# A change to a kernel

A Trainium2 kernel in Tile. Each change is traced through the code before it is run; then its result is given, and at the end why.

## The kernel

This version passes the check below. Parts that the changes do not touch are left out, as marked.

~~~python
from contextlib import ExitStack
import concourse.bass as bass
import concourse.tile as tile
from concourse import mybir
from concourse._compat import with_exitstack
F32 = mybir.dt.float32
BF16 = mybir.dt.bfloat16
I32 = mybir.dt.int32
AF = mybir.ActivationFunctionType
OP = mybir.AluOpType
AX = mybir.AxisListType
DVE = mybir.EngineType.DVE
PE = mybir.EngineType.PE
DRAM = bass.MemoryType.DRAM
PSUM = bass.MemoryType.PSUM
P = 128
D = 256
LN_EPS = 1e-5
# ... lines 19 to 25 stand in the diff
ROW_GROUP = 7
IN_RANGE = "a node tile's number, which this kernel clamps to the last tile"
NODE_BITS = 14
NODE_MASK = (1 << NODE_BITS) - 1
KEY_BIT = 1 << 29
TG16 = 16
def n_chunks(n_edges, n_tiles):
    return (n_edges + n_tiles * (P - 1)) // P
def row_bcast(ap, n):
    return bass.AP(tensor=ap.tensor, offset=ap.offset, ap=[[0, P], [1, n]])
# ... lines 36 to 39 left out
def drain(steps):
    for _ in steps:
        pass
@with_exitstack
def gnn_ffn_kernel(
# ... lines 45 to 59 left out
    ln_gamma,
    ln_beta,
# ... lines 62 to 65 left out
    edge_index,
    out,
):
    nc = tc.nc
    N = x.shape[0]
    NT = (N + P - 1) // P
# ... lines 72 to 78 stand in the diff
        return (EA * (min(N, (t + 1) * P) - t * P) + N * P - 1) // (N * P) + 1
    caps = [share(t) for t in range(NT)]
    CAP = caps[0]
    def row_len(n):
        k = 1
        while k * P < n:
            k *= 2
        return k
    LA, LB = row_len(EA), row_len(EB)
    const = ctx.enter_context(tc.tile_pool(name="const", bufs=1))
    dram = ctx.enter_context(tc.tile_pool(name="dram", bufs=1, space=DRAM))
    diff = const.tile([P, P], F32, name="diff")
    nc.gpsimd.iota(diff, pattern=[[1, P]], base=0, channel_multiplier=-1,
                   allow_small_or_imprecise_dtypes=True)
# ... lines 93 to 98 stand in the diff
    pcol_i = const.tile([P, 1], I32, name="pcol_i")
    nc.gpsimd.iota(pcol_i, pattern=[[1, 1]], base=0, channel_multiplier=1)
    ident = const.tile([P, P], F32, name="ident")
    nc.vector.tensor_scalar(ident, diff, 0.0, None, op0=OP.is_equal)
    upto = const.tile([P, P], F32, name="upto")
    nc.vector.tensor_scalar(upto, diff, 0.0, None, op0=OP.is_ge)
    follow = const.tile([P, P], F32, name="follow")
    nc.vector.tensor_scalar(follow, diff, -1.0, None, op0=OP.is_equal)
    ones = const.tile([P, P], F32, name="ones")
    nc.vector.memset(ones, 1.0)
    bound = const.tile([P, 2], I32, name="bound")
    nc.gpsimd.iota(bound, pattern=[[1, 2]], base=0, channel_multiplier=1)
    nc.vector.tensor_scalar(bound, bound, 7 + NODE_BITS, KEY_BIT, op0=OP.logical_shift_left,
                            op1=OP.bitwise_or)
    bound_f = bound.bitcast(F32)
    signs = const.tile([P, 8], F32, name="signs")
    sign_i = const.tile([P, 8], I32, name="sign_i")
    for i in range(7):
        nc.vector.tensor_scalar(sign_i[:, i : i + 1], pcol_i, 1 << i, None, op0=OP.bitwise_and)
    nc.vector.memset(sign_i[:, 7:8], 0)
    nc.vector.tensor_copy(signs, sign_i)
    nc.vector.tensor_scalar(signs, signs, 0.0, 2.0, op0=OP.is_equal, op1=OP.mult)
# ... lines 121 to 131 stand in the diff
        return dram.tile([n_edges + P * tail], F32, name=tag + "keys"), tail
    def load_keys(pool, tag, s_ap, d_ap, n_edges, shifted=False):
        C, few = divmod(n_edges, P)
        def pair(name, a, n, eng):
            t = pool.tile([P, C], I32, name=tag + name)
            eng.dma_start(t, a[0 : P * C].rearrange("(p c) -> p c", c=C))
            if not few:
                return t, None
            u = pool.tile([P, 1], I32, name=tag + name + "1")
            nc.vector.memset(u, NODE_MASK)
            eng.dma_start(u[: n - P * C], a[P * C : n][:, None])
            return t, u
        d_i = pair("d_i", d_ap, n_edges, nc.sync)
        s_i = pair("s_i", s_ap, n_edges, nc.scalar)
        n_falls = None
        if shifted:
            assert few > 1
            n_i = pair("n_i", d_ap[1:n_edges], n_edges - 1, nc.scalar)
            n_falls = prep.tile([P, 2], F32, name="n_falls")
            for j in range(2):
                nc.vector.scalar_tensor_tensor(n_i[j], d_i[j], 0, n_i[j], op0=OP.add,
                                               op1=OP.is_gt, accum_out=n_falls[:, j : j + 1])
        for d, e in zip(d_i, s_i):
            if d is not None:
                nc.vector.tensor_scalar(d, d, NODE_BITS, KEY_BIT, op0=OP.logical_shift_left,
                                        op1=OP.bitwise_or)
                nc.vector.tensor_tensor(d, d, e, op=OP.bitwise_or)
        return d_i, n_falls
    def put_keys(keys, key, n_edges):
        C, few = divmod(n_edges, P)
# ... lines 162 to 168 stand in the diff
                av = a.rearrange("p (q s r) -> p q s r", s=2, r=j)
                bv = b.rearrange("p (q s r) -> p q s r", s=2, r=j)
                lo, hi = av[:, :, 0, :], av[:, :, 1, :]
                nc.vector.tensor_tensor(bv[:, :, 0, :], lo, hi, op=OP.min)
                nc.vector.tensor_tensor(bv[:, :, 1, :], lo, hi, op=OP.max)
                return
            q = k // (2 * j)
            av = a.rearrange("p (n d q s r) -> p n d q s r", d=2, q=q, s=2, r=j)
            bv = b.rearrange("p (n d q s r) -> p n d q s r", d=2, q=q, s=2, r=j)
            for d in range(2):
                lo, hi = av[:, :, d, :, 0, :], av[:, :, d, :, 1, :]
                nc.vector.tensor_tensor(bv[:, :, d, :, d, :], lo, hi, op=OP.min)
                nc.vector.tensor_tensor(bv[:, :, d, :, 1 - d, :], lo, hi, op=OP.max)
        def turned(a, b, sign):
            for c in range(0, blocks, 4):
                n = min(4, blocks - c)
                ps = psum.tile([P, 4 * P], F32, name="sort_ps")
                for i in range(n):
                    s = slice((c + i) * P, (c + i + 1) * P)
                    nc.tensor.transpose(ps[:, i * P : (i + 1) * P], a[:, s], ident)
                w = slice(c * P, (c + n) * P)
                if sign is None:
# ... lines 191 to 196 stand in the diff
            while j:
                stage(cur, nxt, k, j, False)
                cur, nxt = nxt, cur
                yield
                j //= 2
            k *= 2
        for level in range(8):
            sign = signs[:, level : level + 1]
            if level == 0:
                nc.vector.tensor_scalar(nxt, cur, sign, None, op0=OP.mult)
                cur, nxt = nxt, cur
            else:
# ... lines 209 to 212 left out
                while j:
                    stage(cur, nxt, 1 << level, j, level == 7)
                    cur, nxt = nxt, cur
# ... lines 216 to 218 left out
                cur, nxt = nxt, cur
# ... lines 220 to 227 left out
    def starts(pool, psum, tag, keys, length):
        rows = keys[0 : P * length].rearrange("(p c) -> p c", c=length)
        first = pool.tile([P, 1], F32, name=tag + "first")
        nc.scalar.dma_start(first, rows[:, 0:1])
        ps = psum.tile([P, P], F32, name="list_ps")
        nc.tensor.transpose(ps, first.to_broadcast([P, P]), ident)
        junk = pool.tile([P, P], F32, name=tag + "junk")
        r = pool.tile([P, 4], F32, name=tag + "r")
        nc.vector.tensor_scalar(junk, ps, bound_f[:, 0:1], None, op0=OP.is_lt, op1=OP.add,
                                accum_out=r[:, 0:1])
        nc.vector.tensor_scalar(r[:, 1:2], r[:, 0:1], -1.0, 0.0, op0=OP.add, op1=OP.max)
        r_i = pool.tile([P, 1], I32, name=tag + "r_i")
        nc.vector.tensor_copy(r_i, r[:, 1:2])
        row = pool.tile([P, length], F32, name=tag + "row")
        nc.gpsimd.indirect_dma_start(
            out=row, out_offset=None, in_=rows,
            in_offset=bass.IndirectOffsetOnAxis(ap=r_i[:, 0:1], axis=0))
        below = pool.tile([P, length], BF16, name=tag + "below")
        nc.vector.tensor_scalar(below, row, bound_f[:, 0:1], None, op0=OP.is_lt, op1=OP.add,
                                accum_out=r[:, 2:3])
        start = pool.tile([P, 1], F32, name=tag + "start")
        nc.vector.scalar_tensor_tensor(start, r[:, 1:2], float(length), r[:, 2:3], op0=OP.mult,
                                       op1=OP.add)
        return start
# ... lines 252 to 256 left out
    def chunk_list(pool, psum, tag, keys, n_edges, start, begin, n_list, emit):
        ps = psum.tile([P, P], F32, name="list_ps")
# ... lines 259 to 265 left out
        nc.vector.tensor_scalar(real, pcol, float(NT), None, op0=OP.is_lt)
# ... lines 267 to 271 left out
        two = pool.tile([P, 2], F32, name=tag + "two")
# ... lines 273 to 278 left out
        for c in range(0, n_list, P):
# ... lines 280 to 288 left out
            at = pool.tile([P, 4], F32, name=tag + "at")
# ... lines 290 to 295 left out
            edges = pool.tile([P, P], F32, name=tag + "edges", bufs=2)
# ... lines 297 to 301 left out
    def moments(pool, rows, n, mv, rstd):
        for i in range(n):
            six = pool.tile([P, 6], F32, name="six")
            nc.vector.bn_stats(six, rows[:, i, :])
            nc.vector.bn_aggr(mv[:, i, :], six)
        nc.vector.tensor_scalar(rstd, mv[:, :n, 1], LN_EPS, None, op0=OP.add)
        nc.scalar.activation(rstd, rstd, AF.Sqrt)
        nc.vector.reciprocal(rstd, rstd)
    def load_x(t, g0, g1):
        if g1 * P > N:
            nc.vector.memset(t[:, : g1 - g0], 0.0)
        whole = min(g1, N // P)
        if whole > g0:
            nc.sync.dma_start(t[:, : whole - g0],
                              x[g0 * P : whole * P].rearrange("(t p) d -> p t d", p=P))
# ... lines 317 to 325 stand in the diff
    n_ov = const.tile([1, 2], I32, name="n_ov")
    nodes_cm = tc.tile_pool(name="nodes", bufs=1)
    nodes = nodes_cm.__enter__()
    a_src = nodes.tile([P, CAP, NTP], I32, name="a_src_l")
# ... lines 330 to 336 stand in the diff
    xn = xn_cm.__enter__().tile([P, NT, D], F32, name="xn")
    pre = ExitStack()
    prep = pre.enter_context(tc.tile_pool(name="prep", bufs=1))
    lps = pre.enter_context(tc.tile_pool(name="lps", bufs=2, space=PSUM))
    with tc.tile_pool(name="keysA", bufs=1) as pool:
# ... lines 342 to 351 stand in the diff
        nc.tensor.matmul(ps[:1, :1], n_falls[:, j : j + 1], ones[:, 0:1], start=(j == 0),
                         stop=(j == 1))
    falls_i = prep.tile([1, 1], I32, name="falls_i")
    nc.vector.tensor_copy(falls_i, ps[:1, :1])
    unsorted = nc.values_load(falls_i[0:1, 0:1], min_val=0, max_val=EA,
                              skip_runtime_bounds_check_because="a count of edges")
    with tc.If(unsorted > 0):
        with tc.tile_pool(name="sortA", bufs=1) as pool, tc.tile_pool(
            name="sortA_ps", bufs=2, space=PSUM
        ) as sps:
            one = pool.tile([P, LA], F32, name="a_one")
            two = pool.tile([P, LA], F32, name="a_two")
            rows = keys_a[0 : P * LA].rearrange("(p c) -> p c", p=P)
# ... lines 365 to 377 left out
    lpool = lists.enter_context(tc.tile_pool(name="lists", bufs=1))
# ... lines 379 to 381 left out
    mine = lpool.tile([P, CAP * P + 1], F32, name="mine")
# ... lines 383 to 391 left out
    ps = lps.tile([P, P], F32, name="list_ps")
# ... lines 393 to 398 left out
    KG = 512 // NTP
    for k0 in range(0, CAP, KG):
        n = min(KG, CAP - k0)
        ps = lps.tile([P, KG, NTP], F32, name="turn_ps")
# ... lines 403 to 415 left out
    LO = 16
# ... lines 417 to 424 left out
    with tc.tile_pool(name="deg", bufs=1) as pool, tc.tile_pool(
        name="deg_ps", bufs=2, space=PSUM
    ) as dps:
# ... lines 428 to 435 left out
        step = 1
# ... lines 437 to 464 left out
        ps = lps.tile([P, P], F32, name="list_ps")
        nc.tensor.transpose(ps[:, :NTP], deg_t, ident[:NTP, :NTP])
        nc.vector.tensor_scalar(dis, ps[:, :NTP], 1.0, None, op0=OP.add)
    with tc.tile_pool(name="first", bufs=2) as work:
# ... lines 469 to 482 left out
        with tc.tile_pool(name="ov", bufs=1) as pool:
# ... lines 484 to 489 left out
            def keep(c, edges, at):
                e_i = edges.bitcast(I32)
                s_i = pool.tile([P, P], I32, name="ov_s")
                nc.vector.tensor_scalar(s_i, e_i, NODE_MASK, None, op0=OP.bitwise_and)
                nc.sync.dma_start(ov_src[c : c + P], s_i)
                t_i = pool.tile([P, P], I32, name="ov_t")
                nc.vector.tensor_scalar(t_i, e_i, NODE_BITS, NODE_MASK,
                                        op0=OP.logical_shift_right, op1=OP.bitwise_and)
                nc.vector.tensor_scalar(at[:, 2:3], at[:, 0:1], float(P), None, op0=OP.mult)
                lo = pool.tile([P, P], F32, name="ov_l")
                nc.vector.tensor_scalar(lo, t_i, at[:, 2:3], None, op0=OP.subtract)
                nc.sync.dma_start(ov_lo[c : c + P], lo)
                h_i = pool.tile([P, 1], I32, name="ov_h")
                nc.vector.tensor_copy(h_i, at[:, 0:1])
                nc.sync.dma_start(ov_hi[c : c + P][:, None], h_i)
# ... lines 505 to 515 left out
    rest = nc.values_load(n_ov[0:1, 0:1], min_val=0, max_val=NCA,
                          skip_runtime_bounds_check_because="a count of chunks")
    def beyond(tag, width, psum, base, values):
        with tc.For_i(0, rest, 1) as i, tc.tile_pool(name=tag, bufs=1) as pool:
            s_i = pool.tile([P, 1], I32, name="o_s")
            nc.sync.dma_start(s_i, ov_src[bass.ds(i, 1), :].rearrange("o p -> p o"))
            lo = pool.tile([P, 1], F32, name="o_l")
# ... lines 523 to 525 left out
            oh = pool.tile([P, P], F32, name="o_oh")
# ... lines 527 to 531 left out
            h = nc.values_load(h_i[0:1, 0:1], engines=[eng], min_val=0, max_val=NT - 1,
                               skip_runtime_bounds_check_because=IN_RANGE)
            if base is None:
                a = dis[:, bass.ds(h, 1)]
                nc.vector.tensor_tensor(a, a, pm, op=OP.add)
            else:
                a = pool.tile([P, D], F32, name="o_a")
                nc.sync.dma_start(a, base[bass.ds(h, 1)].rearrange("o p d -> (o p) d"))
                nc.vector.tensor_tensor(a, a, pm, op=OP.add)
                nc.sync.dma_start(base[bass.ds(h, 1)].rearrange("o p d -> (o p) d"), a)
    with tc.tile_pool(name="od_ps", bufs=1, space=PSUM) as ops:
        beyond("od", 1, ops, None, lambda pool, s_i: ones[:, 0:1])
# ... lines 544 to 579 stand in the diff
            eng.tensor_scalar(xn[:, t, :], xn[:, t, :], dis[:, t : t + 1], None, op0=OP.mult)
        nc.sync.dma_start(tables[0][g0 * P : g1 * P].rearrange("(t p) d -> p t d", p=P),
                          xn[:, g0:g1, :])
    for g0, g1 in groups:
        nc.scalar.dma_start(bases[0][g0:g1].rearrange("t p d -> p t d"), xn[:, g0:g1, :])
    xn_cm.__exit__(None, None, None)
    with tc.tile_pool(name="gwork", bufs=3) as work, tc.tile_pool(
        name="gmsg", bufs=24
    ) as msg, tc.tile_pool(name="second", bufs=1) as spool, tc.tile_pool(
        name="sps", bufs=1, space=PSUM
    ) as sps, tc.tile_pool(name="gps_m", bufs=2, space=PSUM) as ps_m, tc.tile_pool(
        name="gps_d", bufs=2, space=PSUM
    ) as ps_d:
        for t, w in zip(Ws, (gW1, gW2, gW3)):
# ... lines 594 to 600 stand in the diff
                nc.tensor.transpose(pt[:, k, :], rows[:, k * P : (k + 1) * P], ident)
            z = work.tile([P, 2, P], F32, name="z")
            nc.scalar.copy(z, pt)
            return z
        def times(z, w, width):
            po = ps_d.tile([P, D], F32, name="po")
            for k in range(2):
                nc.tensor.matmul(po[:, :width], z[:, k, :], w[:, k, :], start=(k == 0),
                                 stop=(k == 1))
            return po
        second = second_list(spool, sps)
        def finish(layer, t, pm):
            own = work.tile([P, D], F32, name="own")
# ... lines 614 to 628 left out
            if layer < 2:
# ... lines 630 to 634 left out
                row = work.tile([P, D], F32, name="row")
# ... lines 636 to 639 left out
            xt = work.tile([P, 1, D], F32, name="xt")
# ... lines 641 to 643 left out
            mv = work.tile([P, 1, 2], F32, name="mv1")
            moments(work, xt, 1, mv, stats[:, t : t + 1, 1])
            nc.vector.tensor_copy(stats[:, t : t + 1, 0], mv[:, :, 0])
            xn = work.tile([P, D], F32, name="xn")
            nc.vector.tensor_scalar(xn, xt[:, 0], stats[:, t, 0:1], stats[:, t, 1:2],
                                    op0=OP.subtract, op1=OP.mult)
# ... lines 650 to 657 stand in the diff
                nc.gpsimd.indirect_dma_start(
                    out=m, out_offset=None, in_=tables[layer],
                    in_offset=bass.IndirectOffsetOnAxis(ap=s_i[:, 0:1], axis=0))
                return m
            beyond(f"o{layer}", D, ps_m, bases[layer], rows_of)
            steps = iter(())
            for t in range(NT):
                pm = ps_m.tile([P, D], F32, name="pm")
                for k in range(caps[t]):
                    m = msg.tile([P, D], F32, name="m")
                    nc.gpsimd.indirect_dma_start(
                        out=m, out_offset=None, in_=tables[layer],
                        in_offset=bass.IndirectOffsetOnAxis(ap=a_src[:, k, t : t + 1], axis=0))
                    oh = msg.tile([P, P], F32, name="oh")
                    nc.vector.tensor_scalar(oh, cols, a_lo[:, k, t : t + 1], None,
                                            op0=OP.is_equal)
                    nc.tensor.matmul(pm, oh, m, start=(k == 0), stop=(k == caps[t] - 1))
                    if k % 3 == 2:
                        next(steps, None)
                drain(steps)
# ... lines 678 to 792 stand in the diff
            tmp16.rearrange("p t (h e) -> p t h e", e=EXPERTS),
            agg.rearrange("p t (h e) -> p t h e", e=EXPERTS),
            den[:, :, :, None].to_broadcast([P, NT, HEADS, EXPERTS]))
        nc.vector.tensor_add(tmp16, tmp16, bg)
        mu = gat.tile([P, NT], F32, name="mu")
        nc.vector.tensor_reduce(mu, tmp16, axis=AX.X, op=OP.add)
        nc.vector.tensor_scalar(mu, mu, 1.0 / HE, None, op0=OP.mult)
        nc.vector.tensor_sub(tmp16, tmp16, mu[:, :, None].to_broadcast([P, NT, HE]))
        sq = gat.tile([P, NT, HE], F32, name="sq")
        nc.vector.tensor_mul(sq, tmp16, tmp16)
        nc.vector.tensor_reduce(mu, sq, axis=AX.X, op=OP.add)
# ... lines 804 to 810 left out
        nc.vector.tensor_reduce(sc, tmp16.rearrange("p t (h e) -> p t e h", e=EXPERTS),
                                axis=AX.X, op=OP.add)
# ... lines 813 to 822 left out
        nc.vector.tensor_reduce(mu, sc, axis=AX.X, op=OP.max)
# ... lines 824 to 826 left out
        nc.vector.tensor_reduce(mu, sc, axis=AX.X, op=OP.add)
        nc.vector.reciprocal(mu, mu)
        nc.vector.tensor_mul(gates, sc, mu[:, :, None].to_broadcast([P, NT, EXPERTS]))
    with tc.tile_pool(name="fw", bufs=1) as fw, tc.tile_pool(
        name="fwork", bufs=2
    ) as work, tc.tile_pool(name="fps", bufs=2, space=PSUM) as fps:
# ... lines 833 to 839 left out
        pb = fps.tile([P, 2 * D], F32, name="pt")
# ... lines 841 to 845 left out
        TG = 4
# ... lines 847 to 865 left out
                    ps = fps.tile([P, TG * P], F32, name="ps")
# ... lines 867 to 910 left out
~~~

## The check

Each version is built for the chip and then run in the instruction-level simulator with its race detector on. The run must end, and the outputs must be finite and agree with the reference within bounds. A version can fail by a data race, a semaphore race, a deadlock, NaN or inf, wrong values, a read of memory that it has not written, or a refusal by the build. The simulator fills memory that was never written with NaN and refuses most reads of bytes that still belong to an earlier tile. Tile gives a tile its slot at its first write; tiles of one tag take their slots in the order in which the code first writes them, while other ready work may be reordered; a deadlock over slots is found when the kernel is built.

## Change 1, to the kernel above

~~~diff
--- before.py
+++ after.py
@@ -19,7 +19,8 @@
 HEADS = 4
 EXPERTS = 4
 HE = HEADS * EXPERTS
-GATHERED = HE + HEADS
+SUMS = HE + HEADS
+ROW = SUMS + HEADS
 FF = 512
 FC = FF // P
 FAR = -1.0e30
@@ -72,7 +73,11 @@
     EA = dst.shape[0]
     EB = edge_index.shape[1]
     NCA = n_chunks(EA, NT)
-    NCB = n_chunks(EB, NT)
+    M = NT * P
+    EL = EB + M
+    assert EB % P == 0 and EL % P == 0 and M <= 1 << NODE_BITS
+    COLS = EL // P
+    BLOCK = max(b for b in range(1, P + 1) if COLS % b == 0)
     NTP = (NT + TG16 - 1) // TG16 * TG16
     groups = [(t, min(t + ROW_GROUP, NT)) for t in range(0, NT, ROW_GROUP)]
     def share(t):
@@ -93,6 +98,8 @@
     cols = const.tile([P, P], F32, name="cols")
     nc.gpsimd.iota(cols, pattern=[[1, P]], base=0, channel_multiplier=0,
                    allow_small_or_imprecise_dtypes=True)
+    cols_h = const.tile([P, P], BF16, name="cols_h")
+    nc.vector.tensor_copy(cols_h, cols)
     pcol = const.tile([P, 1], F32, name="pcol")
     nc.gpsimd.iota(pcol, pattern=[[1, 1]], base=0, channel_multiplier=1,
                    allow_small_or_imprecise_dtypes=True)
@@ -121,11 +128,13 @@
     nc.vector.tensor_scalar(signs, signs, -1.0, None, op0=OP.add)
     dis = const.tile([P, NTP], F32, name="dis")
     stats = const.tile([P, NT, 2], F32, name="stats")
-    hb = const.tile([P, NT, GATHERED], F32, name="hb")
-    ad = const.tile([P, NT, 2 * HEADS], F32, name="ad")
-    b_src = const.tile([P, (NCB + P - 1) // P * P], I32, name="b_src")
-    b_lo = const.tile([P, (NCB + P - 1) // P * P], F32, name="b_lo")
-    hi_b = const.tile([1, (NCB + P - 1) // P * P], I32, name="hi_b")
+    b_src = const.tile([P, COLS], I32, name="b_src")
+    goes_on = const.tile([P, COLS], F32, name="goes_on")
+    fence = const.tile([P, COLS], F32, name="fence")
+    first_dst = const.tile([P, 1], I32, name="first_dst")
+    first_end = const.tile([P, 1], I32, name="first_end")
+    held = const.tile([P, 1], F32, name="held")
+    last_at = const.tile([P, NT], I32, name="last_at")
     def key_space(tag, n_edges, length):
         room = P * length + (CAP + 1) * P
         tail = (room - n_edges + P - 1) // P
@@ -162,7 +171,7 @@
         nc.scalar.dma_start(keys[0 : P * C].rearrange("(p c) -> p c", c=C), key[0].bitcast(F32))
         if few:
             nc.scalar.dma_start(keys[P * C : n_edges][:, None], key[1].bitcast(F32)[:few])
-    def sort_rows(pool, psum, tag, cur, nxt, length):
+    def sort_rows(pool, psum, tag, cur, nxt, length, merge=False):
         blocks = length // P
         def stage(a, b, k, j, up):
             if up:
@@ -191,6 +200,26 @@
                     nc.scalar.copy(b[:, w], ps[:, : n * P])
                 else:
                     nc.vector.tensor_scalar(b[:, w], ps[:, : n * P], sign, None, op0=OP.mult)
+        if merge:
+            turned(cur, nxt, None)
+            cur, nxt = nxt, cur
+            yield
+            j = P // 2
+            while j:
+                stage(cur, nxt, P, j, True)
+                cur, nxt = nxt, cur
+                yield
+                j //= 2
+            turned(cur, nxt, None)
+            cur, nxt = nxt, cur
+            yield
+            j = length // 2
+            while j:
+                stage(cur, nxt, length, j, True)
+                cur, nxt = nxt, cur
+                yield
+                j //= 2
+            return cur
         k = 2
         while k < length:
             j = k // 2
@@ -317,9 +346,11 @@
         if whole < g1:
             nc.sync.dma_start(t[: N - whole * P, whole - g0], x[whole * P : N])
     x2_d = dram.tile([NT * P, D], F32, name="x2_d")
-    ht_d = dram.tile([NT * P, GATHERED], F32, name="ht_d")
+    ht_d = dram.tile([M, ROW], F32, name="ht_d")
+    st_d = dram.tile([EL + P, ROW], F32, name="st_d")
     keys_a, tail_a = key_space("a_", EA, LA)
-    keys_b, tail_b = key_space("b_", EB, LB)
+    keys_b = dram.tile([P * LB], F32, name="b_keys")
+    keys_m = dram.tile([2 * P * LB], F32, name="m_keys")
     ov_src = dram.tile([(NCA + P - 1) // P * P, P], I32, name="ov_src")
     ov_lo = dram.tile([(NCA + P - 1) // P * P, P], F32, name="ov_lo")
     ov_hi = dram.tile([(NCA + P - 1) // P * P], I32, name="ov_hi")
@@ -330,7 +361,7 @@
     a_lo = nodes.tile([P, CAP, NTP], F32, name="a_lo")
     Ws = [nodes.tile([P, 2, D], F32, name=f"gw{i}") for i in range(3)]
     bs = [nodes.tile([P, D], F32, name=f"gb{i}") for i in range(3)]
-    wg = nodes.tile([P, 2, HE], F32, name="wg")
+    wg = nodes.tile([P, 2, ROW], F32, name="wg")
     tables = [dram.tile([NT * P, D], F32, name=f"table{i}") for i in range(3)]
     bases = [dram.tile([NT, P, D], F32, name=f"base{i}") for i in range(3)]
     xn_cm = tc.tile_pool(name="xn", bufs=1)
@@ -342,10 +373,9 @@
         key, n_falls = load_keys(pool, "a_", src, dst, EA, shifted=True)
         for g0, g1 in groups:
             load_x(xn[:, g0:g1], g0, g1)
-        none = pool.tile([P, max(tail_a, tail_b)], F32, name="none")
+        none = pool.tile([P, tail_a], F32, name="none")
         nc.vector.memset(none, NO_EDGE)
-        for keys, n, tail in ((keys_a, EA, tail_a), (keys_b, EB, tail_b)):
-            nc.scalar.dma_start(keys[n:].rearrange("(p c) -> p c", p=P), none[:, :tail])
+        nc.scalar.dma_start(keys_a[EA:].rearrange("(p c) -> p c", p=P), none)
         put_keys(keys_a, key, EA)
     ps = lps.tile([P, P], F32, name="list_ps")
     for j in range(2):
@@ -544,36 +574,109 @@
     nc.scalar.activation(dis, dis, AF.Sqrt)
     nc.vector.reciprocal(dis, dis)
     def second_list(pool, psum):
-        key, _ = load_keys(pool, "b_", edge_index[0], edge_index[1], EB)
-        put_keys(keys_b, key, EB)
-        yield
-        one = pool.tile([P, LB], F32, name="b_one")
-        two = pool.tile([P, LB], F32, name="b_two")
-        rows = keys_b[0 : P * LB].rearrange("(p c) -> p c", p=P)
-        nc.sync.dma_start(one, rows)
-        done = yield from sort_rows(pool, psum, "b_", one, two, LB)
-        nc.sync.dma_start(rows, done)
-        yield
-        start = starts(pool, psum, "b_", keys_b, LB)
-        yield
-        def keep(c, edges, at):
-            e_i = edges.bitcast(I32)
-            ps = psum.tile([P, 2, P], F32, name="sort_ps")
-            nc.tensor.transpose(ps[:, 0, :], edges, ident)
-            nc.tensor.transpose(ps[0:1, 1, :], at[:, 0:1], ident)
-            nc.vector.tensor_copy(hi_b[:, c : c + P], ps[0:1, 1, :])
-            nc.vector.tensor_scalar(b_src[:, c : c + P], ps.bitcast(I32)[:, 0, :], NODE_MASK,
-                                    None, op0=OP.bitwise_and)
-            t_i = pool.tile([P, P], I32, name="b_t")
-            nc.vector.tensor_scalar(t_i, e_i, NODE_BITS, NODE_MASK, op0=OP.logical_shift_right,
-                                    op1=OP.bitwise_and)
-            nc.vector.tensor_scalar(at[:, 2:3], at[:, 0:1], float(P), None, op0=OP.mult)
-            lo = pool.tile([P, P], F32, name="b_l")
-            nc.vector.tensor_scalar(lo, t_i, at[:, 2:3], None, op0=OP.subtract)
-            ps = psum.tile([P, P], F32, name="sort_ps")
-            nc.tensor.transpose(ps, lo, ident)
-            nc.vector.tensor_copy(b_lo[:, c : c + P], ps)
-        yield from chunk_list(pool, psum, "b_", keys_b, EB, start, start, NCB, keep)
+        d_i = pool.tile([P, LB], I32, name="b_d")
+        s_i = pool.tile([P, LB], I32, name="b_s")
+        C = EB // P
+        assert C == LB
+        nc.sync.dma_start(d_i, edge_index[1].rearrange("(p c) -> p c", c=C))
+        nc.scalar.dma_start(s_i, edge_index[0].rearrange("(p c) -> p c", c=C))
+        one = pool.tile([P, 2 * LB], F32, name="b_one")
+        two = pool.tile([P, 2 * LB], F32, name="b_two")
+        hi = pool.tile([P, LB], F32, name="b_hi")
+        lo = pool.tile([P, LB], F32, name="b_lo")
+        yield
+        cur = one[:, :LB]
+        nc.vector.tensor_scalar(cur.bitcast(I32), d_i, NODE_BITS + 1, KEY_BIT | 1 << NODE_BITS,
+                                op0=OP.logical_shift_left, op1=OP.bitwise_or)
+        nc.vector.tensor_tensor(cur.bitcast(I32), cur.bitcast(I32), s_i, op=OP.bitwise_or)
+        yield
+        nc.vector.tensor_scalar(s_i, d_i, 7, None, op0=OP.logical_shift_right)
+        nc.scalar.copy(hi, s_i)
+        nc.vector.tensor_scalar(s_i, d_i, P - 1, None, op0=OP.bitwise_and)
+        nc.scalar.copy(lo, s_i)
+        yield
+        done = yield from sort_rows(pool, psum, "b_", cur, two[:, :LB], LB)
+        nc.sync.dma_start(keys_b.rearrange("(p c) -> p c", c=LB), done)
+        yield
+        half = P // 2
+        nc.sync.dma_start(one[:half], keys_b.rearrange("(p c) -> p c", c=2 * LB))
+        node = pool.tile([P, 2 * LB], I32, name="node")
+        nc.gpsimd.iota(node, pattern=[[-1, 2 * LB]], base=2 * LB - 1, channel_multiplier=0)
+        up = pool.tile([P, 2], F32, name="up")
+        nc.vector.tensor_scalar(up[:, 0:1], pcol, -float(2 * LB), float((P - 1) * 2 * LB),
+                                op0=OP.mult, op1=OP.add)
+        yield
+        nc.vector.tensor_scalar(node, node, up[:, 0:1], float(NODE_MASK), op0=OP.add, op1=OP.min)
+        up_i = two.bitcast(I32)
+        nc.vector.tensor_scalar(up_i[half:], node[half:], NODE_BITS + 1, KEY_BIT,
+                                op0=OP.logical_shift_left, op1=OP.bitwise_or)
+        yield
+        nc.vector.tensor_tensor(one.bitcast(I32)[half:], up_i[half:], node[half:],
+                                op=OP.bitwise_or)
+        yield
+        done = yield from sort_rows(pool, psum, "b_", one, two, 2 * LB, merge=True)
+        nc.sync.dma_start(keys_m.rearrange("(p c) -> p c", c=2 * LB), done)
+        yield
+        all_i = pool.tile([P, COLS], I32, name="all_i")
+        nc.sync.dma_start(all_i, keys_m[0:EL].rearrange("(p c) -> p c", c=COLS).bitcast(I32))
+        yield
+        nc.vector.tensor_scalar(b_src, all_i, NODE_MASK, None, op0=OP.bitwise_and)
+        flag = node[:, :COLS]
+        nc.vector.tensor_scalar(flag, all_i, NODE_BITS, 1, op0=OP.logical_shift_right,
+                                op1=OP.bitwise_and)
+        nc.vector.tensor_copy(goes_on, flag)
+        nc.vector.tensor_scalar(first_dst, all_i[:, 0:1], NODE_BITS + 1, NODE_MASK,
+                                op0=OP.logical_shift_right, op1=OP.bitwise_and)
+        yield
+        nc.vector.tensor_scalar(fence, goes_on, 1.0, -FAR, op0=OP.subtract, op1=OP.mult)
+        nc.gpsimd.iota(node[:, :COLS], pattern=[[1, COLS]], base=-1, channel_multiplier=0)
+        at = two[:, :COLS]
+        nc.vector.tensor_copy(at, node[:, :COLS])
+        yield
+        end = pool.tile([P, 4], F32, name="end")
+        nc.vector.scalar_tensor_tensor(at, goes_on, float(2 * COLS), at, op0=OP.mult, op1=OP.add)
+        nc.vector.tensor_reduce(end[:, 0:1], at, axis=AX.X, op=OP.min)
+        nc.vector.tensor_scalar(held, end[:, 0:1], float(COLS), FAR, op0=OP.is_lt, op1=OP.mult)
+        nc.vector.tensor_scalar(end[:, 0:1], end[:, 0:1], float(COLS - 1), None, op0=OP.min)
+        nc.vector.tensor_scalar(end[:, 1:2], pcol, float(COLS), None, op0=OP.mult)
+        nc.vector.tensor_add(end[:, 1:2], end[:, 1:2], end[:, 0:1])
+        nc.vector.tensor_scalar(end[:, 2:3], pcol, float(EL), None, op0=OP.add)
+        nc.vector.tensor_sub(end[:, 2:3], end[:, 2:3], end[:, 1:2])
+        nc.vector.scalar_tensor_tensor(end[:, 3:4], end[:, 0:1], 0.0, end[:, 2:3], op0=OP.is_lt,
+                                       op1=OP.mult)
+        nc.vector.tensor_add(first_end, end[:, 1:2], end[:, 3:4])
+        yield
+        ps = psum.tile([P, P], F32, name="count_ps")
+        step = 8
+        for c in range(0, C, step):
+            hi_1 = pool.tile([P, step, P], BF16, name="hi_1", bufs=2)
+            lo_1 = pool.tile([P, step, P], BF16, name="lo_1", bufs=2)
+            for i in range(step):
+                nc.vector.tensor_scalar(hi_1[:, i], cols_h, hi[:, c + i : c + i + 1], None,
+                                        op0=OP.is_equal)
+                nc.vector.tensor_scalar(lo_1[:, i], cols_h, lo[:, c + i : c + i + 1], None,
+                                        op0=OP.is_equal)
+            for i in range(step):
+                nc.tensor.matmul(ps, hi_1[:, i], lo_1[:, i], start=(c + i == 0),
+                                 stop=(c + i == C - 1))
+            yield
+        upto_n = pool.tile([P, P], F32, name="upto_n")
+        nc.vector.tensor_copy(upto_n, ps)
+        sums = pool.tile([P, P + 1], F32, name="sums")
+        nc.vector.tensor_tensor_scan(out=sums[:, :P], data0=ones, data1=upto_n, initial=0.0,
+                                     op0=OP.mult, op1=OP.add)
+        yield
+        ps = psum.tile([P, 2, P], F32, name="sort_ps")
+        nc.tensor.matmul(ps[:, 0, 0:1], upto, sums[:, P - 1 : P], start=True, stop=True)
+        nc.vector.tensor_sub(sums[:, P : P + 1], ps[:, 0, 0:1], sums[:, P - 1 : P])
+        nc.vector.scalar_tensor_tensor(sums[:, P : P + 1], pcol, float(P), sums[:, P : P + 1],
+                                       op0=OP.mult, op1=OP.add)
+        nc.vector.scalar_tensor_tensor(sums[:, :P], sums[:, :P], sums[:, P : P + 1], cols,
+                                       op0=OP.add, op1=OP.add)
+        yield
+        ps = psum.tile([P, 2, P], F32, name="sort_ps")
+        nc.tensor.transpose(ps[:, 0, :], sums[:, :P], ident)
+        nc.vector.tensor_copy(last_at, ps[:, 0, :NT])
     for g0, g1 in groups:
         for t in range(g0, g1):
             eng = nc.vector if t % 2 else nc.gpsimd
@@ -594,7 +697,16 @@
             nc.sync.dma_start(t, w.rearrange("(k p) f -> p k f", p=P))
         for t, b in zip(bs, (gb1, gb2, gb3)):
             nc.sync.dma_start(t, row_bcast(b, D))
-        nc.sync.dma_start(wg, W_gat.rearrange("(k p) f -> p k f", p=P))
+        nc.sync.dma_start(wg[:, :, :HE], W_gat.rearrange("(k p) f -> p k f", p=P))
+        for i, a in enumerate((att_src, att_dst)):
+            v = work.tile([P, HE], F32, name="att")
+            nc.scalar.dma_start(v, row_bcast(a, HE))
+            wa = work.tile([P, 2, HE], F32, name="wa")
+            nc.vector.tensor_tensor(wa, wg[:, :, :HE], v[:, None, :].to_broadcast([P, 2, HE]),
+                                    op=OP.mult)
+            nc.vector.tensor_reduce(wg[:, :, HE + i * HEADS : HE + (i + 1) * HEADS],
+                                    wa.rearrange("p k (h e) -> p k h e", e=EXPERTS),
+                                    axis=AX.X, op=OP.add)
         def transposed(rows):
             pt = ps_d.tile([P, 2, P], F32, name="pt")
             for k in range(2):
@@ -650,8 +762,10 @@
             yield
             z = transposed(xn)
             yield
-            ph = times(z, wg, HE)
-            nc.vector.tensor_copy(hb[:, t, :HE], ph[:, :HE])
+            ph = times(z, wg, ROW)
+            hr = work.tile([P, ROW], F32, name="hr")
+            nc.vector.tensor_copy(hr, ph[:, :ROW])
+            nc.sync.dma_start(ht_d[t * P : (t + 1) * P], hr)
         for layer in range(3):
             def rows_of(pool, s_i):
                 m = pool.tile([P, D], F32, name="o_m")
@@ -678,115 +792,150 @@
                 steps = finish(layer, t, pm)
                 next(steps)
                 next(steps)
-                for _ in range(3):
+                for _ in range(2):
                     next(second, None)
             drain(steps)
-        drain(second)
+            if layer == 1:
+                drain(second)
     nodes_cm.__exit__(None, None, None)
     gates = const.tile([P, NT, EXPERTS], F32, name="gates")
-    G = 4
-    chunk_groups = [(k, min(k + G, NCB)) for k in range(0, NCB, G)]
-    with tc.tile_pool(name="gat", bufs=1) as gat, tc.tile_pool(name="gatw", bufs=3) as work:
+    with tc.tile_pool(name="gat", bufs=1) as gat:
+        state_rows = st_d[0:EL].rearrange("(p c) w -> p c w", c=COLS)
+        ends = gat.tile([P, 2 * SUMS], F32, name="ends")
+        none = gat.tile([P, ROW], F32, name="none")
+        nc.vector.memset(none, 0.0)
+        nc.sync.dma_start(st_d[EL:], none)
+        def by_head(v, n):
+            return v[:, :, None, :].to_broadcast([P, HEADS, EXPERTS, n])
+        with tc.tile_pool(name="rows", bufs=3) as rows, tc.tile_pool(
+            name="gatw", bufs=2
+        ) as work:
+            before = gat.tile([P, ROW], F32, name="before")
+            nc.gpsimd.indirect_dma_start(
+                out=before, out_offset=None, in_=ht_d,
+                in_offset=bass.IndirectOffsetOnAxis(ap=first_dst[:, 0:1], axis=0))
+            last_fill, last_m, last_st = before[:, SUMS:], None, None
+            for c0 in range(0, COLS, BLOCK):
+                w = slice(c0, c0 + BLOCK)
+                g = rows.tile([P, BLOCK, ROW], F32, name="g")
+                for c in range(BLOCK):
+                    nc.gpsimd.indirect_dma_start(
+                        out=g[:, c, :], out_offset=None, in_=ht_d,
+                        in_offset=bass.IndirectOffsetOnAxis(ap=b_src[:, c0 + c : c0 + c + 1],
+                                                            axis=0))
+                own = work.tile([P, HEADS, BLOCK], F32, name="own")
+                for h in range(HEADS):
+                    nc.vector.scalar_tensor_tensor(own[:, h], goes_on[:, w], 1.0,
+                                                   g[:, :, SUMS + h], op0=OP.subtract,
+                                                   op1=OP.mult)
+                fill = work.tile([P, HEADS, BLOCK], F32, name="fill")
+                for h in range(HEADS):
+                    nc.vector.tensor_tensor_scan(out=fill[:, h], data0=goes_on[:, w],
+                                                 data1=own[:, h], initial=last_fill[:, h : h + 1],
+                                                 op0=OP.mult, op1=OP.subtract)
+                last_fill = fill[:, :, BLOCK - 1]
+                e = work.tile([P, HEADS, BLOCK], F32, name="e")
+                nc.vector.tensor_tensor(e, g[:, :, HE:SUMS].rearrange("p c h -> p h c"), fill,
+                                        op=OP.add)
+                nc.vector.scalar_tensor_tensor(e, e, 0.2, e, op0=OP.mult, op1=OP.max)
+                m = work.tile([P, HEADS, BLOCK + 1], F32, name="m")
+                if last_m is None:
+                    nc.vector.memset(m[:, :, 0:1], FAR)
+                else:
+                    nc.vector.tensor_copy(m[:, :, 0], last_m)
+                for h in range(HEADS):
+                    nc.vector.tensor_tensor_scan(out=m[:, h, 1:], data0=fence[:, w],
+                                                 data1=e[:, h], initial=m[:, h, 0:1],
+                                                 op0=OP.add, op1=OP.max)
+                last_m = m[:, :, BLOCK]
+                f = work.tile([P, 2, HEADS, BLOCK], F32, name="f")
+                nc.vector.tensor_tensor(f[:, 0], m[:, :, :BLOCK],
+                                        fence[:, None, w].to_broadcast([P, HEADS, BLOCK]),
+                                        op=OP.add)
+                nc.vector.tensor_sub(f[:, 0], f[:, 0], m[:, :, 1:])
+                nc.vector.tensor_sub(f[:, 1], e, m[:, :, 1:])
+                nc.scalar.activation(f, f, AF.Exp)
+                mg = work.tile([P, HEADS, EXPERTS, BLOCK], F32, name="mg")
+                nc.vector.tensor_mul(
+                    mg, g[:, :, :HE].rearrange("p c (h e) -> p h e c", e=EXPERTS),
+                    by_head(f[:, 1], BLOCK))
+                st = rows.tile([P, BLOCK, ROW], F32, name="st")
+                for j in range(SUMS):
+                    h = j // EXPERTS if j < HE else j - HE
+                    nc.vector.tensor_tensor_scan(
+                        out=st[:, :, j], data0=f[:, 0, h],
+                        data1=mg[:, h, j % EXPERTS] if j < HE else f[:, 1, h],
+                        initial=0.0 if last_st is None else last_st[:, j : j + 1],
+                        op0=OP.mult, op1=OP.add)
+                last_st = st[:, BLOCK - 1]
+                nc.scalar.copy(st[:, :, SUMS:].rearrange("p c h -> p h c"), m[:, :, 1:])
+                nc.sync.dma_start(state_rows[:, w, :], st)
+            nc.vector.tensor_copy(ends[:, :SUMS], last_st[:, :SUMS])
+            nc.vector.tensor_copy(
+                ends[:, SUMS : SUMS + HE].rearrange("p (h e) -> p h e", e=EXPERTS),
+                last_m[:, :, None].to_broadcast([P, HEADS, EXPERTS]))
+            nc.vector.tensor_copy(ends[:, SUMS + HE :], last_m)
+        with tc.tile_pool(name="carry_ps", bufs=1, space=PSUM) as cps:
+            pc = cps.tile([SUMS, 3, P], F32, name="pc")
+            nc.tensor.transpose(pc[:, 0, :], ends[:, :SUMS], ident)
+            nc.tensor.transpose(pc[:, 1, :], ends[:, SUMS:], ident)
+            nc.tensor.transpose(pc[:, 2, :], held.to_broadcast([P, SUMS]), ident)
+            row = gat.tile([SUMS, 3, P], F32, name="row")
+            nc.vector.tensor_copy(row, pc)
+            top = gat.tile([SUMS, P + 1], F32, name="top")
+            nc.vector.memset(top[:, 0:1], FAR)
+            nc.vector.tensor_tensor_scan(out=top[:, 1:], data0=row[:, 2], data1=row[:, 1],
+                                         initial=FAR, op0=OP.add, op1=OP.max)
+            fac = gat.tile([SUMS, 2, P], F32, name="fac")
+            nc.vector.tensor_add(fac[:, 0], top[:, :P], row[:, 2])
+            nc.vector.tensor_sub(fac[:, 0], fac[:, 0], top[:, 1:])
+            nc.vector.tensor_sub(fac[:, 1], row[:, 1], top[:, 1:])
+            nc.scalar.activation(fac, fac, AF.Exp)
+            nc.vector.tensor_mul(fac[:, 1], fac[:, 1], row[:, 0])
+            total = gat.tile([SUMS, P + 1], F32, name="total")
+            nc.vector.memset(total[:, 0:1], 0.0)
+            nc.vector.tensor_tensor_scan(out=total[:, 1:], data0=fac[:, 0], data1=fac[:, 1],
+                                         initial=0.0, op0=OP.mult, op1=OP.add)
+            mine = gat.tile([P, ROW], F32, name="mine")
+            nc.gpsimd.indirect_dma_start(
+                out=mine, out_offset=None, in_=st_d,
+                in_offset=bass.IndirectOffsetOnAxis(ap=first_end[:, 0:1], axis=0))
+            pb = cps.tile([P, 2, SUMS], F32, name="pb")
+            nc.tensor.transpose(pb[:, 0, :], total[:, :P], ident[:SUMS, :SUMS])
+            nc.tensor.transpose(pb[:, 1, :], top[:, :P], ident[:SUMS, :SUMS])
+            came = gat.tile([P, 2, SUMS], F32, name="came")
+            nc.vector.tensor_copy(came, pb)
+        mix = gat.tile([P, 2, HEADS], F32, name="mix")
+        both = gat.tile([P, HEADS], F32, name="both")
+        nc.vector.tensor_tensor(both, came[:, 1, HE:], mine[:, SUMS:], op=OP.max)
+        nc.vector.tensor_sub(mix[:, 0], came[:, 1, HE:], both)
+        nc.vector.tensor_sub(mix[:, 1], mine[:, SUMS:], both)
+        nc.scalar.activation(mix, mix, AF.Exp)
+        for i, v in enumerate((came[:, 0], mine)):
+            nc.vector.tensor_mul(
+                v[:, :HE].rearrange("p (h e) -> p h e", e=EXPERTS),
+                v[:, :HE].rearrange("p (h e) -> p h e", e=EXPERTS),
+                mix[:, i, :, None].to_broadcast([P, HEADS, EXPERTS]))
+            nc.vector.tensor_mul(v[:, HE:SUMS], v[:, HE:SUMS], mix[:, i])
+        nc.vector.tensor_add(mine[:, :SUMS], mine[:, :SUMS], came[:, 0])
+        nc.gpsimd.indirect_dma_start(
+            out=st_d, out_offset=bass.IndirectOffsetOnAxis(ap=first_end[:, 0:1], axis=0),
+            in_=mine, in_offset=None)
+        ag = gat.tile([P, NT, ROW], F32, name="ag")
+        for t in range(NT):
+            nc.gpsimd.indirect_dma_start(
+                out=ag[:, t, :], out_offset=None, in_=st_d,
+                in_offset=bass.IndirectOffsetOnAxis(ap=last_at[:, t : t + 1], axis=0))
         tmp16 = gat.tile([P, NT, HE], F32, name="tmp16")
         def vec16(name, v):
             t = gat.tile([P, HE], F32, name=name)
             nc.sync.dma_start(t, row_bcast(v, HE))
-            return t, t[:, None, :].to_broadcast([P, NT, HE])
-        _, a_s = vec16("a_s", att_src)
-        _, a_d = vec16("a_d", att_dst)
-        _, bg = vec16("bg", b_gat)
-        _, gam = vec16("gam", ln_gamma)
-        _, bet = vec16("bet", ln_beta)
-        h_all = hb[:, :, :HE]
-        for a, o in ((a_s, hb[:, :, HE:]), (a_d, ad[:, :, :HEADS])):
-            nc.vector.tensor_mul(tmp16, h_all, a)
-            nc.vector.tensor_reduce(o, tmp16.rearrange("p t (h e) -> p t h e", e=EXPERTS),
-                                    axis=AX.X, op=OP.add)
-        nc.sync.dma_start(ht_d.rearrange("(t p) w -> p t w", p=P), hb)
-        a_src, a_dst, emax = hb[:, :, HE:], ad[:, :, :HEADS], ad[:, :, HEADS:]
-        nc.vector.tensor_copy(emax, a_src)
-        gm = gat.tile([P, NCB, GATHERED], F32, name="gm")
-        with tc.tile_pool(name="aps", bufs=2, space=PSUM) as aps:
-            for k0, k1 in chunk_groups:
-                n = k1 - k0
-                pl = aps.tile([P, G, P], F32, name="pl")
-                for i in range(n):
-                    nc.gpsimd.indirect_dma_start(
-                        out=gm[:, k0 + i, :], out_offset=None, in_=ht_d,
-                        in_offset=bass.IndirectOffsetOnAxis(ap=b_src[:, k0 + i : k0 + i + 1], axis=0))
-                    nc.tensor.transpose(pl[:, i, :],
-                                        b_lo[:, k0 + i : k0 + i + 1].to_broadcast([P, P]), ident)
-                neg = work.tile([P, G, P], F32, name="neg")
-                nc.vector.tensor_scalar(neg[:, :n], pl[:, :n], pcol, FAR, op0=OP.not_equal,
-                                        op1=OP.mult)
-                for i in range(n):
-                    k = k0 + i
-                    pa = aps.tile([P, HEADS, P], F32, name="pa", bufs=3)
-                    for j in range(HEADS):
-                        nc.tensor.transpose(
-                            pa[:, j, :],
-                            gm[:, k, HE + j : HE + j + 1].to_broadcast([P, P]), ident)
-                    held = work.tile([P, HEADS, P], F32, name="held")
-                    nc.vector.tensor_tensor(held, pa,
-                                            neg[:, i, None, :].to_broadcast([P, HEADS, P]),
-                                            op=OP.add)
-                    top = work.tile([P, HEADS], F32, name="top")
-                    nc.vector.tensor_reduce(top, held, axis=AX.X, op=OP.max)
-                    h = nc.values_load(hi_b[0:1, k : k + 1], engines=[DVE], min_val=0,
-                                       max_val=NT - 1, skip_runtime_bounds_check_because=IN_RANGE)
-                    e = ad[:, bass.ds(h, 1), HEADS:]
-                    nc.vector.tensor_tensor(e, e, top[:, None, :], op=OP.max)
-        nc.vector.tensor_add(emax, emax, a_dst)
-        nc.vector.scalar_tensor_tensor(emax, emax, 0.2, emax, op0=OP.mult, op1=OP.max)
-        ag = gat.tile([P, NT, GATHERED], F32, name="ag")
-        own = gat.tile([P, NT, HEADS], F32, name="own")
-        nc.vector.tensor_add(own, a_src, a_dst)
-        nc.vector.scalar_tensor_tensor(own, own, 0.2, own, op0=OP.mult, op1=OP.max)
-        nc.vector.tensor_sub(own, own, emax)
-        nc.scalar.activation(ag[:, :, HE:], own, AF.Exp)
-        nc.vector.tensor_mul(
-            ag[:, :, :HE].rearrange("p t (h e) -> p t h e", e=EXPERTS),
-            h_all.rearrange("p t (h e) -> p t h e", e=EXPERTS),
-            ag[:, :, HE:, None].to_broadcast([P, NT, HEADS, EXPERTS]))
-        with tc.tile_pool(name="bps", bufs=2, space=PSUM) as bps:
-            for k0, k1 in chunk_groups:
-                n = k1 - k0
-                pl = bps.tile([P, G, P], F32, name="pl")
-                for i in range(n):
-                    nc.tensor.transpose(pl[:, i, :],
-                                        b_lo[:, k0 + i : k0 + i + 1].to_broadcast([P, P]), ident)
-                at = work.tile([P, G, P], F32, name="at")
-                nc.vector.tensor_scalar(at[:, :n], pl[:, :n], pcol, None, op0=OP.is_equal)
-                pe = bps.tile([P, G, 2 * HEADS], F32, name="pe")
-                for i in range(n):
-                    h = nc.values_load(hi_b[0:1, k0 + i : k0 + i + 1], engines=[PE], min_val=0,
-                                       max_val=NT - 1, skip_runtime_bounds_check_because=IN_RANGE)
-                    nc.tensor.matmul(pe[:, i, :], at[:, i, :], ad[:, bass.ds(h, 1), :],
-                                     start=True, stop=True)
-                e = work.tile([P, G, HEADS], F32, name="e")
-                e = e[:, :n]
-                nc.vector.tensor_add(e, gm[:, k0:k1, HE:], pe[:, :n, :HEADS])
-                nc.vector.scalar_tensor_tensor(e, e, 0.2, e, op0=OP.mult, op1=OP.max)
-                nc.vector.tensor_sub(e, e, pe[:, :n, HEADS:])
-                nc.vector.tensor_scalar(e, e, 0.0, None, op0=OP.min)
-                mg = work.tile([P, G, GATHERED], F32, name="mg")
-                nc.scalar.activation(mg[:, :n, HE:], e, AF.Exp)
-                nc.vector.tensor_mul(
-                    mg[:, :n, :HE].rearrange("p t (h e) -> p t h e", e=EXPERTS),
-                    gm[:, k0:k1, :HE].rearrange("p t (h e) -> p t h e", e=EXPERTS),
-                    mg[:, :n, HE:, None].to_broadcast([P, n, HEADS, EXPERTS]))
-                for i in range(n):
-                    k = k0 + i
-                    oh = work.tile([P, P], F32, name="oh")
-                    nc.vector.tensor_scalar(oh, cols, b_lo[:, k : k + 1], None, op0=OP.is_equal)
-                    pg = bps.tile([P, GATHERED], F32, name="pg")
-                    nc.tensor.matmul(pg, oh, mg[:, i, :], start=True, stop=True)
-                    h = nc.values_load(hi_b[0:1, k : k + 1], engines=[DVE], min_val=0,
-                                       max_val=NT - 1, skip_runtime_bounds_check_because=IN_RANGE)
-                    a = ag[:, bass.ds(h, 1), :]
-                    nc.vector.tensor_tensor(a, a, pg[:, None, :], op=OP.add)
-        den = own
-        nc.vector.tensor_scalar(den, ag[:, :, HE:], 1e-16, None, op0=OP.add)
+            return t[:, None, :].to_broadcast([P, NT, HE])
+        bg = vec16("bg", b_gat)
+        gam = vec16("gam", ln_gamma)
+        bet = vec16("bet", ln_beta)
+        den = gat.tile([P, NT, HEADS], F32, name="den")
+        nc.vector.tensor_scalar(den, ag[:, :, HE:SUMS], 1e-16, None, op0=OP.add)
         nc.vector.reciprocal(den, den)
         agg = ag[:, :, :HE]
         nc.vector.tensor_mul(
~~~

### Trace

1. The diff, hunk by hunk.
- Constants: SUMS = 20, ROW = 24.
- Sizes: M = NT·128, EL = EB + M, COLS = EL/128, and BLOCK, the largest divisor of COLS up to 128.
- `cols_h`: a bf16 column index.
- Const tiles: `hb`, `ad`, `b_lo`, `hi_b` go. `goes_on`, `fence`, `first_dst`, `first_end`, `held`, `last_at` come.
- `sort_rows`: a `merge` branch.
- DRAM: `ht_d` [M,24], `st_d` [EL+128,24], `keys_b` without tail, `keys_m`.
- `wg`: widened to 24 columns.
- `none`: `tail_a` only.
- `second_list`: rewritten, with PSUM tags `sort_ps` and `count_ps`.
- Attention vectors are folded into `wg`, and `finish` writes `ht_d`.
- Two pulls per tile instead of three, with a drain at layer 1.
- The GAT part: scans, then a carry across partitions, a scatter and a final gather.

2. Key layout. An edge key is `KEY_BIT | 1 << NODE_BITS | dst << 15 | src`. dst has 14 bits and fills 15..28, so bit 29 stays separate. The immediate 2^29 + 2^14 is exact even as fp32. As a float, the largest exponent field is 0x7F, so there is no NaN. A node key has flag 0 and its own number as source, so it sorts before its edges and acts as the self loop.

3. Are the node keys descending, as a bitonic merge needs? `node` starts as 2LB-1-c, then gains (127-p)·2LB. At p=127 the last column is 0; at p=64, c=0 it is 128·LB-1, capped at 16383. So rows 64..127 descend in flat order. Rows 0..63 come from `keys_b` with c=2·LB, exactly 64 rows, ascending. All of `one` is written before the merge. Operands of the `[half:]` instructions all start at partition 64.

4. Merge. `turned` transposes each 128-column block; `stage(..., P, j, True)` for j = 64..1 compares partitions 64..1 apart. A second `turned` restores rows, then j = LB..1 runs along the row. That is the whole merge of 256·LB keys, with min always first. Every swap of `cur` and `nxt` matches a write. Nodes from M upward lie past all edges, so the first EL keys hold every edge and nodes 0..M-1. If M is 16384 the capped copies equal node 16383, which could shift that last segment. Whether N reaches that is not printed. EB must also be at least M, else the `keys_m[0:EL]` view does not fit. The inputs are not shown, and `assert C == LB` fixes EB as 128 times a power of two.

5. Flags, for a row whose first start is at column e. `at` is c-1 at starts and at least 2·COLS-1 elsewhere. The minimum is e-1. For e=0, `end[:,0]` = -1 and `first_end` = EL+p, a spare row. For e=5 it is p·COLS+4. With no start it is capped at COLS-1, and `held` is 0; otherwise `held` is FAR. Values stay below 2^24 for the 14-bit graph sizes expected, and the int32 outputs are whole numbers.

6. Counts. `hi_1` and `lo_1` are exact one-hots in bf16. The matmul gives ps[hi, lo] = edges with that dst, one group with start only at c+i = 0. It spans yields; can another start clear it? It sits alone in `count_ps`, a tag of its own, so its bank is not shared. The scan with `ones` accumulates along lo; `upto` (column ≥ row) sums rows up to and including i, and subtracting the own total leaves the exclusive base. Adding 128·p and `cols` gives edges up to the node plus the node number, the zero-based index of the segment's last entry. The transpose puts it at `last_at[lo, t]`, the shape that the final gather uses.

7. PSUM during this phase: `sort_ps` 1, `count_ps` 1, `pm` 2, `pt` and `po` 4, total 8 among the printed tags. `beyond`'s own tile name is left out. `count_ps` takes the place of the removed `list_ps`. The two later `sort_ps` tiles follow each other, the first one's last read (`tensor_sub`) coming before the second's write, so one slot suffices.

8. Projection. `wg` columns 0..15 come from the DMA, 16..19 and 20..23 from the two `tensor_reduce` calls. All 24 are written before `times(z, wg, ROW)`. h·att equals x·(W·att), apart from rounding. Every `t` writes its 128 rows of `ht_d`, including padding rows, which derive from `load_x`'s zero fill.

9. Scans, first block. `own` is -a_dst at a start, 0 otherwise; `fill` = goes_on·prev - own, so a_dst at a start and held after. For a row that begins mid-segment the initial is `before[:, SUMS:]`, gathered by `first_dst`. `m` starts at FAR and becomes max(fence + prev, e): exactly e at a start. `f[:,0]` is exp(about -1e30) = 0 there, otherwise exp(prev - new). Nothing is infinite: the lowest sum is about -2e30. A middle block takes `last_fill`, `last_m`, `last_st` from the preceding tile. Does two-slot rotation destroy them? The slot is reused one block later, after that reader; the third block waits only for finished readers. `st` has j = 0..19 by scan and 20..23 by `nc.scalar.copy`, so the DMA reads only written bytes.

10. Carry. `ends` columns: 20 sums, 16 repeated maxima, 4 maxima; all 40 written. `pc` is 1536 B per partition, one bank. top[p+1] = max(held + top[p], m); `total` uses the same factors. Column p of each is what enters partition p. For p=0 that is 0 and FAR, and its first key is node 0, so its target is the spare row. Spare rows are zeroed by `none`, so the gather into `mine` reads written data. The mix rescales both sides to their common max. Column slice `came[:, 1, HE:]` is the per-head maximum, aligned with `mine[:, SUMS:]`.

11. Scatter. Are destinations unique? Each `first_end` lies in row p's own range or is EL+p, so yes; the Trainium skill warns about repeated indices and that DMAs sharing a queue are not ordered. Block stores, gather of `mine`, scatter and the final gathers all name the DRAM tile `st_d`, and Tile orders accesses to its tiles by semaphore. The whole-tile operand of each indirect access overlaps every block store.

12. Operand legality. In the added lines GpSimd touches only SBUF and DRAM: iotas and indirect DMAs. DVE instructions have at most one PSUM input. `mg` uses three free dimensions, like the existing four-index multiplies. PSUM writes are fp32.

13. Space. Taking BLOCK at its cap of 128, `g` and `st` cost 2·3·12,288 = 73,728 B, and the gatw tiles about 41 KB. `nodes` is closed by then and `gm` is gone, so ample room remains. In `spool` the growth is some tens of KB at most for moderate LB; its total cannot be formed.

14. Removed names. `NCB`, `GATHERED`, `tail_b`, `hi_b`, `h_all` have no reader in the printed remainder. `vec16` now returns the broadcast alone, and its callers bind one value. `den` is a new tile of the same shape.

15. Weighing. No fault follows from the printed lines. The riskiest access is the scatter into `st_d` followed by the `last_at` gathers; the distinct `first_end` rows and the shared `st_d` tile close it. What remains is the unseen input size against the asserts, `spool` space, and an operand rule in the scans. The forecast is a pass.

Verdict before the run: it passes the check (chance of passing: 77 in 100).

### Result

The version passed the check. It also gave the right result on a Trainium2 chip.

## Why change 1 passed

A near version produced NaN or inf:

~~~text
NonfiniteError: st_d_105 has 264 nan elements, 8.59375% of the runs that the gather moves
~~~

From that version to this one:

~~~diff
--- before.py
+++ after.py
@@ -803,4 +803,7 @@
         state_rows = st_d[0:EL].rearrange("(p c) w -> p c w", c=COLS)
         ends = gat.tile([P, 2 * SUMS], F32, name="ends")
+        none = gat.tile([P, ROW], F32, name="none")
+        nc.vector.memset(none, 0.0)
+        nc.sync.dma_start(st_d[EL:], none)
         def by_head(v, n):
             return v[:, :, None, :].to_broadcast([P, HEADS, EXPERTS, n])
~~~

The easiest break is a read of spare rows in `st_d`. The tile has `EL + P` rows, but the block stores through `state_rows` cover only `st_d[0:EL]`. A partition whose first key is itself a segment start (e = 0) has `end[:, 0:1]` = -1, so `first_end` becomes EL + p, a row that no block stores. `nc.sync.dma_start(st_d[EL:], none)`, fed by the memset of `none`, writes all 128 spare rows with zeros before the gather into `mine`.

The near version lacks exactly those three lines. Its message counts 264 nan elements at 8.59375%: 264 / 24 columns is 11 rows, and 11 / 128 is 8.59375%. Likely 11 partitions began with a start, partition 0 surely among them, and fetched unwritten rows. The message names `st_d_105` and a gather, which fits the gather into `mine`.

The deciding rule comes from the check: the simulator fills memory that was never written with NaN, and the near version's gather met it in the spare rows of `st_d`. By the code, the scatter returns spare contents to the same EL + p rows, and `last_at` reaches only rows below EL. Stale finite bytes there would likely not touch the output on a chip; that is not run.

The trace in hindsight. The forecast was right. Step 5 found that e = 0 leads to `EL+p`, and step 10 closed it: "Spare rows are zeroed by `none`". That is the near version's fault, although step 15 ranked the scatter followed by the `last_at` gathers as riskiest.

Step 9 is right for `fill` and `m`: `gatw` has bufs=2, so the slot of block k returns at block k+2, one block after its reader in block k+1. Its "two-slot rotation" does not fit `last_st`: `st` lies in `rows` with bufs=3, and its slot returns at k+3. The conclusion stands for all three.

The pass settles the doubts about M against EB and the capped nodes (steps 3 and 4) for these inputs, PSUM (step 7) and `spool` space (step 13). Steps 4, 7 and 13 rested on unprinted sizes or names; step 11's overlap of operands was assumed.

To carry over. When a change sends some lanes of an indirect gather to spare rows past the data, check that an instruction writes those rows before the gather, even if their values cannot reach the output. Count which lanes can take the spare index, the first partition included.
